# Regrouping of the GpSimd semaphore waits ahead of the gather and scatter DMAs in the routed expert loop

A Trainium2 kernel in raw Bass, reviewed for correctness before it was run.

## The reference

~~~python
import numpy as np
import jax
import jax.numpy as jnp
def _softmax(x, axis=-1):
    return jax.nn.softmax(x, axis=axis)
def _gelu(x):
    return jax.nn.gelu(x, approximate=True)
def _silu(x):
    return jax.nn.silu(x)
def _sigmoid(x):
    return jax.nn.sigmoid(x)
def _layernorm(x, axis=-1, eps=1e-05):
    m = jnp.mean(x, axis=axis, keepdims=True)
    v = jnp.var(x, axis=axis, keepdims=True)
    return (x - m) / jnp.sqrt(v + eps)
def _scatter_add(tgt, idx, src, axis=0):
    return tgt.at[idx].add(src)
def _segment_sum(src, seg, n):
    return jax.ops.segment_sum(src, seg, n)
kernel_name = 'mk_adaln_d1_jaxref_r8_c11021'
def setup_inputs(seed: int=0):
    np.random.seed(seed)
    _w = jnp.asarray
    def _L0_attn_setup():
        import jax, jax.numpy as jnp
        import numpy as np
        H = 4
        M = 64
        EPS = 1e-05
        CLAMP = 32.0
        def _rope(x):
            B, T, Hh, D = x.shape
            half = D // 2
            inv_freq = 1.0 / 10000.0 ** (jnp.arange(half, dtype=jnp.float32) / half)
            ang = jnp.arange(T, dtype=jnp.float32)[:, None] * inv_freq[None, :]
            cos = jnp.cos(ang)[None, :, None, :]
            sin = jnp.sin(ang)[None, :, None, :]
            x1, x2 = (x[..., :half], x[..., half:])
            return jnp.concatenate([x1 * cos - x2 * sin, x2 * cos + x1 * sin], axis=-1)
        def _forward(hidden_states, Wq, Wk, Wv, Wg, Wo, sk_w1, sk_w2, sk_b2, sv_w1, sv_w2, sv_b2, gnorm_w):
            x = hidden_states
            B, T, D = x.shape
            Dk = D // H
            Dv = D // H
            q = (x @ Wq).reshape(B, T, H, Dk)
            k = (x @ Wk).reshape(B, T, H, Dk)
            v = (x @ Wv).reshape(B, T, H, Dv)
            q = _rope(q)
            k = _rope(k)
            q = q.transpose(0, 2, 1, 3)
            k = k.transpose(0, 2, 1, 3)
            v = v.transpose(0, 2, 1, 3)
            sk = jnp.clip(x @ sk_w1 @ sk_w2 + sk_b2, -CLAMP, CLAMP).reshape(B, T, H, M).transpose(0, 2, 1, 3)
            sv = jnp.clip(x @ sv_w1 @ sv_w2 + sv_b2, -CLAMP, CLAMP).reshape(B, T, H, M).transpose(0, 2, 1, 3)
            scale = Dk ** (-0.5)
            mask = jnp.tril(jnp.ones((T, T), dtype=bool))
            wk = jnp.exp(sk)
            zk = jnp.cumsum(wk, axis=2)
            S = jnp.einsum('bhtd,bhsd->bhts', q, k)
            S = jnp.where(mask, S, 0.0)
            logits = jnp.einsum('bhts,bhsm->bhtm', S, wk) * scale / zk
            p = jax.nn.softmax(logits, axis=-1)
            wv = jnp.exp(sv)
            zv = jnp.cumsum(wv, axis=2)
            A = jnp.einsum('bhtm,bhsm->bhts', p / zv, wv)
            A = jnp.where(mask, A, 0.0)
            o = jnp.einsum('bhts,bhsd->bhtd', A, v)
            o = o.transpose(0, 2, 1, 3)
            g = (x @ Wg).reshape(B, T, H, Dv)
            on = o * jax.lax.rsqrt(jnp.mean(o * o, axis=-1, keepdims=True) + EPS) * gnorm_w
            o = on * g * jax.nn.sigmoid(g)
            return o.reshape(B, T, H * Dv) @ Wo
        key = jax.random.key(seed)
        ks = jax.random.split(key, 10)
        B, T, D = (2, 256, 128)
        low = 16
        def w(k, shape, s=0.02):
            return jax.random.normal(k, shape, dtype=jnp.float32) * s
        return {'hidden_states': jax.random.normal(ks[0], (B, T, D), dtype=jnp.float32), 'Wq': w(ks[1], (D, D)), 'Wk': w(ks[2], (D, D)), 'Wv': w(ks[3], (D, D)), 'Wg': w(ks[4], (D, D)), 'Wo': w(ks[5], (D, D)), 'sk_w1': w(ks[6], (D, low)), 'sk_w2': w(ks[7], (low, H * M)), 'sk_b2': jnp.zeros((H * M,), dtype=jnp.float32), 'sv_w1': w(ks[8], (D, low)), 'sv_w2': w(ks[9], (low, H * M)), 'sv_b2': jnp.zeros((H * M,), dtype=jnp.float32), 'gnorm_w': jnp.ones((D // H,), dtype=jnp.float32)}
    _L0_attn_in = _L0_attn_setup()
    def _L0_ffn_setup():
        import jax, jax.numpy as jnp
        import numpy as np
        EPS = 1e-05
        def _ln_stats(x):
            mu = jnp.mean(x, axis=-1, keepdims=True)
            var = jnp.mean((x - mu) ** 2, axis=-1, keepdims=True)
            return (x - mu) * jax.lax.rsqrt(var + EPS)
        B, S, H, I, E = (2, 256, 128, 512, 8)
        key = jax.random.key(seed)
        ks = jax.random.split(key, 8)
        inp = {'hidden_states': jax.random.normal(ks[0], (B, S, H), dtype=jnp.float32), 'router_ln_w': jnp.ones((H,), jnp.float32), 'router_ln_b': jnp.zeros((H,), jnp.float32), 'router_w': jax.random.normal(ks[1], (H, E), dtype=jnp.float32) * 0.02, 'router_b': jnp.zeros((E,), jnp.float32), 'exp_ln_w': jnp.ones((E, H), jnp.float32), 'exp_ln_b': jnp.zeros((E, H), jnp.float32), 'w1': jax.random.normal(ks[2], (E, H, I), dtype=jnp.float32) * 0.02, 'b1': jnp.zeros((E, I), jnp.float32), 'w2': jax.random.normal(ks[3], (E, I, H), dtype=jnp.float32) * 0.02, 'b2': jnp.zeros((E, H), jnp.float32), 'out_ln_w': jnp.ones((H,), jnp.float32), 'out_ln_b': jnp.zeros((H,), jnp.float32)}
        return inp
    _L0_ffn_in = _L0_ffn_setup()
    _L0_c = _w((lambda *s: np.random.randn(*s).astype(np.float32) * 0.05)(16, 128))
    _L0_wmod = _w((lambda *s: np.random.randn(*s).astype(np.float32) * 0.05)(128, 6 * 128) * 128 ** (-0.5))
    _d = {'L0_attn_hidden_states': _L0_attn_in['hidden_states'], 'L0_attn_Wq': _L0_attn_in['Wq'], 'L0_attn_Wk': _L0_attn_in['Wk'], 'L0_attn_Wv': _L0_attn_in['Wv'], 'L0_attn_Wg': _L0_attn_in['Wg'], 'L0_attn_Wo': _L0_attn_in['Wo'], 'L0_attn_sk_w1': _L0_attn_in['sk_w1'], 'L0_attn_sk_w2': _L0_attn_in['sk_w2'], 'L0_attn_sk_b2': _L0_attn_in['sk_b2'], 'L0_attn_sv_w1': _L0_attn_in['sv_w1'], 'L0_attn_sv_w2': _L0_attn_in['sv_w2'], 'L0_attn_sv_b2': _L0_attn_in['sv_b2'], 'L0_attn_gnorm_w': _L0_attn_in['gnorm_w'], 'L0_ffn_router_ln_w': _L0_ffn_in['router_ln_w'], 'L0_ffn_router_ln_b': _L0_ffn_in['router_ln_b'], 'L0_ffn_router_w': _L0_ffn_in['router_w'], 'L0_ffn_router_b': _L0_ffn_in['router_b'], 'L0_ffn_exp_ln_w': _L0_ffn_in['exp_ln_w'], 'L0_ffn_exp_ln_b': _L0_ffn_in['exp_ln_b'], 'L0_ffn_w1': _L0_ffn_in['w1'], 'L0_ffn_b1': _L0_ffn_in['b1'], 'L0_ffn_w2': _L0_ffn_in['w2'], 'L0_ffn_b2': _L0_ffn_in['b2'], 'L0_ffn_out_ln_w': _L0_ffn_in['out_ln_w'], 'L0_ffn_out_ln_b': _L0_ffn_in['out_ln_b'], 'L0_c': _L0_c, 'L0_wmod': _L0_wmod}
    _x0 = _d['L0_attn_hidden_states']
    _d['L0_attn_hidden_states'] = jax.random.normal(jax.random.fold_in(jax.random.key(seed), 1), (16, 256, 128), dtype=_x0.dtype)
    del _x0
    return _d
def reference(L0_attn_hidden_states, L0_attn_Wq, L0_attn_Wk, L0_attn_Wv, L0_attn_Wg, L0_attn_Wo, L0_attn_sk_w1, L0_attn_sk_w2, L0_attn_sk_b2, L0_attn_sv_w1, L0_attn_sv_w2, L0_attn_sv_b2, L0_attn_gnorm_w, L0_ffn_router_ln_w, L0_ffn_router_ln_b, L0_ffn_router_w, L0_ffn_router_b, L0_ffn_exp_ln_w, L0_ffn_exp_ln_b, L0_ffn_w1, L0_ffn_b1, L0_ffn_w2, L0_ffn_b2, L0_ffn_out_ln_w, L0_ffn_out_ln_b, L0_c, L0_wmod):
    def _L0_attn_ref(hidden_states, Wq, Wk, Wv, Wg, Wo, sk_w1, sk_w2, sk_b2, sv_w1, sv_w2, sv_b2, gnorm_w):
        import jax, jax.numpy as jnp
        import numpy as np
        H = 4
        M = 64
        EPS = 1e-05
        CLAMP = 32.0
        def _rope(x):
            B, T, Hh, D = x.shape
            half = D // 2
            inv_freq = 1.0 / 10000.0 ** (jnp.arange(half, dtype=jnp.float32) / half)
            ang = jnp.arange(T, dtype=jnp.float32)[:, None] * inv_freq[None, :]
            cos = jnp.cos(ang)[None, :, None, :]
            sin = jnp.sin(ang)[None, :, None, :]
            x1, x2 = (x[..., :half], x[..., half:])
            return jnp.concatenate([x1 * cos - x2 * sin, x2 * cos + x1 * sin], axis=-1)
        def _forward(hidden_states, Wq, Wk, Wv, Wg, Wo, sk_w1, sk_w2, sk_b2, sv_w1, sv_w2, sv_b2, gnorm_w):
            x = hidden_states
            B, T, D = x.shape
            Dk = D // H
            Dv = D // H
            q = (x @ Wq).reshape(B, T, H, Dk)
            k = (x @ Wk).reshape(B, T, H, Dk)
            v = (x @ Wv).reshape(B, T, H, Dv)
            q = _rope(q)
            k = _rope(k)
            q = q.transpose(0, 2, 1, 3)
            k = k.transpose(0, 2, 1, 3)
            v = v.transpose(0, 2, 1, 3)
            sk = jnp.clip(x @ sk_w1 @ sk_w2 + sk_b2, -CLAMP, CLAMP).reshape(B, T, H, M).transpose(0, 2, 1, 3)
            sv = jnp.clip(x @ sv_w1 @ sv_w2 + sv_b2, -CLAMP, CLAMP).reshape(B, T, H, M).transpose(0, 2, 1, 3)
            scale = Dk ** (-0.5)
            mask = jnp.tril(jnp.ones((T, T), dtype=bool))
            wk = jnp.exp(sk)
            zk = jnp.cumsum(wk, axis=2)
            S = jnp.einsum('bhtd,bhsd->bhts', q, k)
            S = jnp.where(mask, S, 0.0)
            logits = jnp.einsum('bhts,bhsm->bhtm', S, wk) * scale / zk
            p = jax.nn.softmax(logits, axis=-1)
            wv = jnp.exp(sv)
            zv = jnp.cumsum(wv, axis=2)
            A = jnp.einsum('bhtm,bhsm->bhts', p / zv, wv)
            A = jnp.where(mask, A, 0.0)
            o = jnp.einsum('bhts,bhsd->bhtd', A, v)
            o = o.transpose(0, 2, 1, 3)
            g = (x @ Wg).reshape(B, T, H, Dv)
            on = o * jax.lax.rsqrt(jnp.mean(o * o, axis=-1, keepdims=True) + EPS) * gnorm_w
            o = on * g * jax.nn.sigmoid(g)
            return o.reshape(B, T, H * Dv) @ Wo
        return _forward(hidden_states, Wq, Wk, Wv, Wg, Wo, sk_w1, sk_w2, sk_b2, sv_w1, sv_w2, sv_b2, gnorm_w)
    def _L0_ffn_ref(hidden_states, router_ln_w, router_ln_b, router_w, router_b, exp_ln_w, exp_ln_b, w1, b1, w2, b2, out_ln_w, out_ln_b):
        import jax, jax.numpy as jnp
        import numpy as np
        EPS = 1e-05
        def _ln_stats(x):
            mu = jnp.mean(x, axis=-1, keepdims=True)
            var = jnp.mean((x - mu) ** 2, axis=-1, keepdims=True)
            return (x - mu) * jax.lax.rsqrt(var + EPS)
        K = 2
        x = hidden_states
        xhat = _ln_stats(x)
        router_logits = (xhat * router_ln_w + router_ln_b) @ router_w + router_b
        routing_weights, selected = jax.lax.top_k(router_logits, K)
        routing_weights = jax.nn.softmax(routing_weights, axis=-1)
        xn = xhat[None] * exp_ln_w[:, None, None, :] + exp_ln_b[:, None, None, :]
        h = jnp.einsum('ebsh,ehi->ebsi', xn, w1) + b1[:, None, None, :]
        h = jax.nn.gelu(h, approximate=False)
        eo = jnp.einsum('ebsi,eih->ebsh', h, w2) + b2[:, None, None, :]
        eo = jnp.moveaxis(eo, 0, 2)
        gathered = jnp.take_along_axis(eo, selected[..., None], axis=2)
        combined = jnp.sum(routing_weights[..., None] * gathered, axis=2)
        return _ln_stats(combined) * out_ln_w + out_ln_b
    x = L0_attn_hidden_states
    mod = (_silu(L0_c) @ L0_wmod).reshape(L0_c.shape[0], 6, 1, -1)
    sa, ca, ga, sb, cb, gb = (mod[:, 0], mod[:, 1], mod[:, 2], mod[:, 3], mod[:, 4], mod[:, 5])
    ga = (2 * (ga >= 0) - 1) * jnp.maximum(jnp.abs(ga), 0.25)
    gb = (2 * (gb >= 0) - 1) * jnp.maximum(jnp.abs(gb), 0.25)
    h = _layernorm(x, axis=-1) * (1 + ca) + sa
    x = x + ga * _L0_attn_ref(h, L0_attn_Wq, L0_attn_Wk, L0_attn_Wv, L0_attn_Wg, L0_attn_Wo, L0_attn_sk_w1, L0_attn_sk_w2, L0_attn_sk_b2, L0_attn_sv_w1, L0_attn_sv_w2, L0_attn_sv_b2, L0_attn_gnorm_w)
    h = _layernorm(x, axis=-1) * (1 + cb) + sb
    x = x + gb * _L0_ffn_ref(h, L0_ffn_router_ln_w, L0_ffn_router_ln_b, L0_ffn_router_w, L0_ffn_router_b, L0_ffn_exp_ln_w, L0_ffn_exp_ln_b, L0_ffn_w1, L0_ffn_b1, L0_ffn_w2, L0_ffn_b2, L0_ffn_out_ln_w, L0_ffn_out_ln_b)
    return x
_drawn_inputs = setup_inputs
def setup_inputs(seed=0):
    import zlib
    import numpy as np
    out = dict(_drawn_inputs(seed))
    spreads = {'L0_attn_sk_b2': (0.0, 0.8),
     'L0_attn_sv_b2': (0.0, 0.8),
     'L0_attn_gnorm_w': (1.0, 0.6),
     'L0_ffn_router_ln_w': (1.0, 0.2),
     'L0_ffn_router_ln_b': (0.0, 0.1),
     'L0_ffn_router_b': (0.0, 0.1),
     'L0_ffn_exp_ln_w': (1.0, 0.6),
     'L0_ffn_exp_ln_b': (0.0, 0.662),
     'L0_ffn_b1': (0.0, 0.1),
     'L0_ffn_b2': (0.0, 0.1),
     'L0_ffn_out_ln_w': (1.0, 0.2),
     'L0_ffn_out_ln_b': (0.0, 0.339)}
    factors = {'L0_attn_Wq': 8.0,
     'L0_attn_Wk': 8.0,
     'L0_attn_Wv': 2.851,
     'L0_attn_Wg': 2.966,
     'L0_attn_Wo': 2.755,
     'L0_attn_sk_w1': 8.0,
     'L0_attn_sk_w2': 8.0,
     'L0_attn_sv_w1': 8.0,
     'L0_attn_sv_w2': 8.0}
    for name, (base, spread) in spreads.items():
        noise = np.random.default_rng([zlib.crc32(name.encode()), seed]).standard_normal(out[name].shape)
        drawn = base * np.exp(spread * noise) if base else spread * noise
        out[name] = jnp.asarray(drawn.astype(out[name].dtype))
    for name, factor in factors.items():
        out[name] = (out[name] * factor).astype(out[name].dtype)
    return out
~~~

## The kernel before

This version passed the check below.

Parts that the change does not touch are left out, as marked.

~~~python
import numpy as np
from contextlib import ExitStack
import concourse.bass as bass
from concourse import mybir
F32 = mybir.dt.float32
BF16 = mybir.dt.bfloat16
U32 = mybir.dt.uint32
ACT = mybir.ActivationFunctionType
ALU = mybir.AluOpType
AX = mybir.AxisListType
P = 128
NB = 16
T = 256
D = 128
H = 4
HD = D // H
M = 64
LOW = 16
NE = 8
FF = 512
NC = FF // P
NT = NB * T // P
EPS = 1e-5
CLAMP = 32.0
UNROLL = 4
PEEL = 4
LAST_LAG = 4
def build(nc, inp, out, debug=None):
    with ExitStack() as ctx:
        def sb(name, shape, dt=F32):
            return ctx.enter_context(nc.sbuf_tensor(name, shape, dt))
        def sem(name):
            return ctx.enter_context(nc.semaphore(name))
        banks = [ctx.enter_context(nc.psum_tensor(f"bank{i}", [P, 512], F32)) for i in range(8)]
# ... lines 35 to 54 left out
        mod_dram = nc.dram_tensor("mod_dram", [NB, 4 * D], F32, kind="Internal").ap()
        R_LNW, R_LNB, R_RW, R_RB, R_GN, R_C, R_B1 = 0, 8, 16, 17, 18, 32, 48
        NROW = R_B1 + NE * NC
        GA, SB_, CB, GB = 0, 1, 2, 3
# ... lines 59 to 62 left out
        xhat_dram = nc.dram_tensor("xhat_dram", [P * NT, D], F32, kind="Internal").ap()
# ... lines 64 to 103 left out
        S = {n: sem(n) for n in names}
# ... lines 105 to 161 left out
        N_W = 15
        @block.gpsimd
        def _(pool):
            def gate_step(a, k):
                need(pool, "sig_rdy", a)
                nc.gpsimd.tensor_tensor(gate[:, k, :], g_sb[:, k % 2, :], eg[:, k % 2, :], ALU.mult).then_inc(S["gate_rdy"], 1)
            nc.gpsimd.memset(ident[:], 1.0).then_inc(S["set_pool"], 1)
            nc.gpsimd.memset(headmean[:], 1.0 / HD).then_inc(S["set_pool"], 1)
            nc.gpsimd.memset(halves[:], -0.5).then_inc(S["set_pool"], 1)
            nc.gpsimd.memset(headmask[:], 1.0).then_inc(S["set_pool"], 1)
            pool.wait_ge(S["set_pool"], 4)
            nc.gpsimd.affine_select(out=ident[:], in_=ident[:], compare_op=ALU.is_equal, fill=0.0, base=0,
                                    pattern=[[-1, P]], channel_multiplier=1).then_inc(S["set_pool"], 1)
            for n, hm in enumerate((headmean[:].rearrange("p (h c) -> p h c", h=H), headmask[:])):
                w = hm.shape[2]
                nc.gpsimd.affine_select(out=hm, in_=hm, compare_op=ALU.is_ge, fill=0.0, base=0,
                                        pattern=[[-HD, H], [0, w]], channel_multiplier=1).then_inc(S["set_pool"], 1)
                pool.wait_ge(S["set_pool"], 6 + 2 * n)
                nc.gpsimd.affine_select(out=hm, in_=hm, compare_op=ALU.is_ge, fill=0.0, base=HD - 1,
                                        pattern=[[HD, H], [0, w]], channel_multiplier=-1).then_inc(S["set_pool"], 1)
            def iteration(i, k):
                a, b, c, e, d = i, i - 1, i - 2, i - 3, i - 4
                kb, kc, ke, kd = (k - 1) % 4, (k - 2) % 4, (k - 3) % 4, (k - 4) % 4
                if live(a):
                    need(pool, "ve1_rdy", a)
                    nc.gpsimd.tensor_tensor(rs1[:], ve1[:], halves[:], ALU.pow).then_inc(S["rstd1_rdy"], 1)
                if live(b):
                    gate_step(b, kb)
                if live(c):
                    pool.wait_ge(S[f"modb_ld{kc}"], slot_loads(c, kc))
                    if isinstance(c, int) and c == 0:
                        pool.wait_ge(S["vec_rdy"], 2)
                    need(pool, "out_mm", c - 2)
                    nc.gpsimd.tensor_tensor(Wob[:, kc % 2, :], Wog[:], modb[:, kc, GA * D:(GA + 1) * D],
                                            ALU.mult).then_inc(S["wob_rdy"], 1)
                if live(e):
                    need(pool, "ve2_rdy", e)
                    nc.gpsimd.tensor_tensor(rs2[:], ve2[:], halves[:], ALU.pow).then_inc(S["rstd2_rdy"], 1)
                if live(b):
                    need_apart(pool, "s_copied", b)
                    causal(S_sb, "s_masked")
                if live(a):
                    need(pool, "ropemul_rdy", a)
                    need(pool, "s_mm", a - 2)
                    nc.gpsimd.tensor_tensor(qT[:], rot[:, k % 2, 0, :], rot[:, k % 2, 1, :], ALU.add).then_inc(S["q_rdy"], 1)
                    need_apart(pool, "q_rdy", a)
                    for h in range(H):
                        nc.gpsimd.tensor_scalar(Qx[:, k % 2, h, :], qT[:], headmask[:, h, 0:1], 1.0, ALU.mult, ALU.mult)
                    nc.gpsimd.tensor_tensor(kT[:, k % 2, :], rot[:, k % 2, 2, :], rot[:, k % 2, 3, :],
                                            ALU.add).then_inc(S["rope_rdy"], 1)
                if live(e):
                    need(pool, "ve3_rdy", e)
                    nc.gpsimd.tensor_tensor(rs3[:], ve3[:], halves[:], ALU.pow).then_inc(S["rstd3_rdy"], 1)
                if live(c):
                    need_apart(pool, "a_copied", c)
                    causal(A_sb, "a_masked")
                if live(a):
                    need_apart(pool, "eg_rdy", a)
                    nc.gpsimd.tensor_scalar(eg[:, k % 2, :], eg[:, k % 2, :], 1e18, 0.0, ALU.min, ALU.max).then_inc(S["egc_rdy"], 1)
                if live(b):
                    need(pool, "rsum_rdy", b)
                    for tile in range(2):
                        v = lgs[:, kb % 2, tile, :].rearrange("p (h m) -> p h m", h=H)
                        last = nc.gpsimd.tensor_tensor(v, v, rsum[:, tile, :].unsqueeze(2).broadcast_to([P, H, M]), ALU.mult)
                    last.then_inc(S["pnorm_rdy"], 1)
            def causal(buf, name):
# ... lines 228 to 232 left out
                last.then_inc(S[name], 1)
            pipeline(pool, iteration)
        @block.scalar
        def _(act):
# ... lines 237 to 513 left out
                    need(pe, "wob_rdy", e)
                    for tile in range(2):
                        last = mm(b7[:, tile * D:(tile + 1) * D], onT[:, ke % 2, tile * P:(tile + 1) * P], Wob[:, ke % 2, :],
                                  start=True, stop=True)
                    last.then_inc(S["out_mm"], 1)
                if live(c):
                    need(pe, "pnorm_rdy", c)
                    need(pe, "rsln_rdy", c - 1)
                    for pair in range(2):
                        for tile in range(2):
                            last = tp(b6[:, pair * T + tile * P:pair * T + (tile + 1) * P],
                                      lgs[:, kc % 2, tile, pair * P:(pair + 1) * P], ident[:])
                    last.then_inc(S["pT_tp"], 1)
                if live(b):
                    need(pe, "rope_rdy", b)
                    need(pe, "a_copied", b - 2)
                    kk = kT[:, kb % 2, :]
                    for n in range(2):
                        mm(banks[n][:], kk[:, 0:P], Qx[:, kb % 2, 2 * n:2 * n + 2, :], start=True, stop=True)
                    mm(banks[2][:], kk[:, P:T], Qx[:, kb % 2, :, P:T], start=True, stop=True).then_inc(S["s_mm"], 1)
                if live(d):
                    need(pe, "xhat_rdy", d)
                    need(pe, "wk_tok_rdy", b)
                    if isinstance(d, int):
                        need(pe, "rlog_rdy", d - 1)
                    for tile in range(2):
                        last = tp(b3[:, T + tile * P:T + (tile + 1) * P], xhat[:, kd % 2, tile, :], ident[:])
                    last.then_inc(S["xhatT_tp"], 1)
                if live(a):
                    need(pe, "xn_rdy", a)
                    need(pe, "wk_tok_rdy", b)
                    for tile in range(2):
                        last = tp(b3[:, tile * P:(tile + 1) * P], xn[:, k % 2, tile, :], ident[:])
                    last.then_inc(S["xT_tp"], 1)
                    need(pe, "hT_rdy", a)
                    need(pe, "wexp_rdy", a - 1)
                    hh = hT[:, k % 2, :]
                    for bank, w, wr in ((b4, Wq, Wqr), (b5, Wk, Wkr)):
                        mm(bank[:, 0:T], w[:], hh, start=True, stop=True)
                        last = mm(bank[:, T:2 * T], wr[:], hh, start=True, stop=True)
                    last.then_inc(S["qk_mm"], 1)
                if live(d):
                    need(pe, "xhatT_rdy", d)
                    for tile in range(2):
                        last = mm(b3[:, T + tile * NE:T + (tile + 1) * NE], xhatT[:, kd % 2, tile * P:(tile + 1) * P], routwg[:],
                                  start=True, stop=True)
                    last.then_inc(S["rlog_mm"], 1)
                if live(a):
                    need(pe, "xhatT_rdy", d)
                    for tile in range(2):
                        last = mm(b3[:, tile * D:(tile + 1) * D], hT[:, k % 2, tile * P:(tile + 1) * P], Wv[:], start=True, stop=True)
                    last.then_inc(S["v_mm"], 1)
                if live(b):
                    need(pe, "s_masked", b)
                    need(pe, "wk_tok_rdy", b)
                    need(pe, "x1_rdy", e)
                    for pair in range(2):
                        for ch in range(2):
                            for half in range(2):
                                h = 2 * pair + half
                                w = wk_tok[:, kb % 2, ch, h * M:(h + 1) * M]
                                o = b7[half * M:(half + 1) * M, pair * T + ch * P:(pair + 1) * T]
                                r = S_sb[:, pair, half * T:(half + 1) * T] if ch == 0 else \
                                    S_sb[:, 2, h * P:(h + 1) * P]
                                last = mm(o, w, r, start=ch == 0, stop=ch == 1)
                    last.then_inc(S["lg_mm"], 1)
                if live(c):
                    need(pe, "px_rdy", c)
                    need(pe, "s_copied", b)
                    for pair in range(2):
                        mm(banks[pair][:], wvT[:, kc, pair, 0:P], Px[:, kc % 2, 2 * pair:2 * pair + 2, :], start=True, stop=True)
                        last = mm(banks[2][:, pair * T:(pair + 1) * T], wvT[:, kc, pair, P:T],
                                  Px[:, kc % 2, 2 * pair:2 * pair + 2, P:T], start=True, stop=True)
                    last.then_inc(S["a_mm"], 1)
                if live(a):
                    need(pe, "v_rdy", a)
                    need(pe, "rlog_rdy", d)
                    mm(b3[0:2 * LOW, T:2 * T], low1[:], hT[:, k % 2, :], start=True, stop=True)
                    mm(b3[:, 0:T], Wg[:], hT[:, k % 2, :], start=True, stop=True).then_inc(S["glt_mm"], 1)
                if live(b):
                    need(pe, "lg2_rdy", b)
                    need(pe, "px_rdy", c)
                    for tile in range(2):
                        for pair in range(2):
                            last = tp(b6[:, tile * T + pair * P:tile * T + (pair + 1) * P],
                                      lg2[:, kb % 2, pair, tile * P:(tile + 1) * P], ident[:])
                    last.then_inc(S["lgtok_tp"], 1)
                if live(c):
                    need(pe, "a_masked", c)
                    need(pe, "lg2_rdy", b)
                    need(pe, "x1_rdy", e)
                    for ch in range(2):
                        for h in range(H):
                            r = A_sb[:, h // 2, (h % 2) * T:(h % 2 + 1) * T] if ch == 0 else A_sb[:, 2, h * P:(h + 1) * P]
                            last = mm(b7[h * HD:(h + 1) * HD, ch * P:T], v_tok[:, kc, ch, h * HD:(h + 1) * HD], r,
                                      start=ch == 0, stop=ch == 1)
                    last.then_inc(S["oT_mm"], 1)
                if live(a):
                    need(pe, "lT_rdy", a)
                    need(pe, "ropemul_rdy", a)
                    for n in range(4):
                        last = mm((b4, b5)[n // 2][:, (n % 2) * T:(n % 2 + 1) * T], low2[:, n, :], lT[:, k % 2, :], start=True, stop=True)
                    last.then_inc(S["skv_mm"], 1)
                if live(c):
                    need(pe, "sq_rdy", c)
                    need(pe, "lgsub_rdy", b)
                    need(pe, "px_rdy", c)
                    mm(b6[:, 0:T], headmean[:], sq[:], start=True, stop=True).then_inc(S["ms_mm"], 1)
            pipeline(pe, iteration)
        ctx.close()
        ctx = outer
        NC2 = 2 * NT
        STEPS = 8
        NS = -(-(NC2 + NE - 1) // STEPS) * STEPS
        NROUND = NS // STEPS
        LAG_T, LAG_U, LAG_D = 3, 4, 5
        RING = 4
        GROUP = 4
        NG = NT // GROUP
        I32 = mybir.dt.int32
        b1T = sb("b1T", [P, NE * NC])
        b2b = sb("b2b", [P, NE, D])
        olw, olb = sb("olw", [P, D]), sb("olb", [P, D])
        gbb = sb("gbb", [P, NB, D])
        outw = sb("outw", [P, NB, D])
        iota_e = sb("iota_e", [P, NE])
        iota_lo = sb("iota_lo", [P, P])
        iota_hi = sb("iota_hi", [P, NS])
        dest1 = sb("dest1", [P, NC2])
        spare = sb("spare", [P, NS])
        upper = sb("upper", [P, P])
        top, topi = sb("top", [P, NT, 8]), sb("topi", [P, NT, 8], U32)
        topf = sb("topf", [P, NT, 2])
        pw = sb("pw", [P, NT, 4])
        onehot = sb("onehot", [P, NE, NC2])
        tot = sb("tot", [P, NE, NC2])
        cum = sb("cum", [P, NE, NC2])
        ones_c = sb("ones_c", [P, NE * NC2])
        cnt = sb("cnt", [P, NE]); cnt_i = sb("cnt_i", [P, NE], I32); ntile = sb("ntile", [P, NE]); tend = sb("tend", [P, NE])
        shift = sb("shift", [P, NE])
        slot_f = sb("slot_f", [P, NC2]); slot_i = sb("slot_i", [P, NC2], I32)
        hi_i = sb("hi_i", [P, NC2], I32); lo_i = sb("lo_i", [P, NC2], I32)
        hi_f = sb("hi_f", [P, NC2]); lo_f = sb("lo_f", [P, NC2])
        ohlo = sb("ohlo", [P, NC2, P]); ohhi = sb("ohhi", [P, NC2, NS])
        past = sb("past", [P, NE - 1, NS])
        exp_f = sb("exp_f", [P, NS]); exp_i = sb("exp_i", [P, NS], I32)
        code = sb("code", [P, NS]); empty = sb("empty", [P, NS])
        idx = sb("idx", [P, NS, 2], U32)
        idxr = sb("idxr", [P, STEPS, 2], U32)
        xg = sb("xg", [P, RING, D])
        xgT = sb("xgT", [P, 2, P])
        w1c = sb("w1c", [P, 2, FF]); b1c = sb("b1c", [P, 2, NC])
        hid = sb("hid", [P, 2, NC, P])
        y = sb("y", [P, RING, D])
        ROWS = P * NC2 + P * NS
        y_dram = nc.dram_tensor("y_dram", [ROWS, D], F32, kind="Internal").ap()
        yk = sb("yk", [P, 3, GROUP, 2, D])
        y0 = sb("y0", [P, 2, GROUP, D])
        acc = sb("acc", [P, 2, GROUP, D])
        st4, mv4, ve4, rs4 = sb("st4", [P, GROUP, 6]), sb("mv4", [P, 2, GROUP, 2]), sb("ve4", [P, GROUP]), sb("rs4", [P, GROUP])
        halves4 = sb("halves4", [P, GROUP])
        yn = sb("yn", [P, GROUP, D]); yo = sb("yo", [P, GROUP, D])
        names = """f_ld f_ops f_w1 f_b1mm f_b1 f_iota f_s0 f_s f_oh f_count slot_rdy inv_rdy inv_mm idx_set f_fin
            idxr_rdy gath0 gath1 gath2 gath3 tile_tp xgT_rdy w1c_rdy up_mm hid_rdy down_mm y_rdy scat0 scat1 scat2 scat3
            yk_ld0 yk_ld1 yk_ld2 y0_rdy acc_rdy st4_rdy mv4_rdy ve4_rdy rs4_rdy yn_rdy yo_rdy out_rdy out_st""".split()
        S.update({n: sem(n) for n in names})
        block = ctx.enter_context(nc.Block())
        up_bank, down_bank, tile_bank = banks[0:2], banks[2:4], banks[4:6]
        NF_OPS = 3
        def need_tile(eng, name, n, k):
            if isinstance(n, int) and not 0 <= n * STEPS + k < NS:
                return
            eng.wait_ge(S[name], n * STEPS + k + 1)
        def need_ring(eng, name, n, k):
            if isinstance(n, int) and not 0 <= n * STEPS + k < NS:
                return
            eng.wait_ge(S[f"{name}{k % RING}"], (n * (STEPS // RING) + k // RING + 1) * 16)
        def has_tile(n, k):
            return not isinstance(n, int) or 0 <= n * STEPS + k < NS
        def tiles(eng, step):
            for k in range(STEPS):
                step(0, k)
            with eng.Fori(1, NROUND) as n:
                for k in range(STEPS):
                    step(n, k)
            for k in range(LAG_D + 1):
                step(NROUND, k)
        def groups(eng, step, lag):
            step(0, True)
            with eng.Fori(1, NG) as g:
                step(g, True)
            if lag:
                step(NG, False)
        @block.sync
        def _(sp):
            sp.dma_start(b2b[:], inp["b2"].rearrange("e d -> (e d)").partition_broadcast(P).rearrange("p (e d) -> p e d", e=NE)).then_inc(S["f_ld"], 16)
            sp.dma_start(olw[:], inp["out_ln_w"].partition_broadcast(P)).then_inc(S["f_ld"], 16)
            sp.dma_start(olb[:], inp["out_ln_b"].partition_broadcast(P)).then_inc(S["f_ld"], 16)
            sp.dma_start(gbb[:], mod_dram[:, GB * D:(GB + 1) * D].partition_broadcast(P)).then_inc(S["f_ld"], 16)
            for r in range(RING):
                sp.wait_ge(S[f"scat{r}"], 16 * (NS // RING))
            yv = y_dram[0:P * NC2, :].rearrange("(p g c) d -> p g (c d)", p=P, g=NG)
            ov = out.rearrange("b (c p) d -> p (b c) d", p=P)
            def load(g, r):
                sp.dma_start(yk[:, r, :, :, :].rearrange("p t k d -> p (t k d)"), yv[:, g, :]).then_inc(S[f"yk_ld{r}"], 16)
            for g in range(NG):
                if g >= 3:
                    sp.wait_ge(S["acc_rdy"], g - 2)
                load(g, g % 3)
            for g in range(NG):
                sp.wait_ge(S["out_rdy"], g + 1)
                sp.dma_start(ov[:, g * GROUP:(g + 1) * GROUP, :], x_sb[:, g * GROUP:(g + 1) * GROUP, :]).then_inc(S["out_st"], 16)
            sp.wait_ge(S["out_st"], 16 * NG)
        @block.gpsimd
        def _(pool):
            small = dict(allow_small_or_imprecise_dtypes=True)
            nc.gpsimd.iota(iota_e[:], pattern=[[1, NE]], base=0, channel_multiplier=0, **small)
            nc.gpsimd.iota(iota_lo[:], pattern=[[1, P]], base=0, channel_multiplier=0, **small)
            nc.gpsimd.iota(iota_hi[:], pattern=[[1, NS]], base=0, channel_multiplier=0, **small)
            nc.gpsimd.iota(dest1[:], pattern=[[1, NC2]], base=1, channel_multiplier=NC2, **small)
            nc.gpsimd.iota(spare[:], pattern=[[P, NS]], base=P * NC2 + 1, channel_multiplier=1, **small)
            nc.gpsimd.memset(ones_c[:], 1.0)
            nc.gpsimd.memset(upper[:], 1.0).then_inc(S["f_iota"], 1)
            pool.wait_ge(S["f_iota"], 1)
            nc.gpsimd.affine_select(out=upper[:], in_=upper[:], compare_op=ALU.is_ge, fill=0.0, base=-1,
                                    pattern=[[1, P]], channel_multiplier=-1)
            nc.gpsimd.memset(halves4[:], -0.5).then_inc(S["f_iota"], 1)
            for r in range(2):
                pool.wait_ge(S[f"xhat_st{r}"], 16 * NB // 2)
            def step(n, k):
                if has_tile(n, k):
                    need_tile(pool, "tile_tp", n, k - RING)
                    need_tile(pool, "idxr_rdy", n, k)
                    pool.wait_ge(S["f_iota"], 2)
                    nc.gpsimd.indirect_dma_start(xg[:, k % RING, :], None, xhat_dram,
                                                 bass.IndirectOffsetOnAxis(idxr[:, k, 0:1], 0)).then_inc(S[f"gath{k % RING}"], 16)
                if has_tile(n, k - LAG_D):
                    need_tile(pool, "y_rdy", n, k - LAG_D)
                    pool.wait_ge(S["f_iota"], 2)
                    kk = (k - LAG_D) % STEPS
                    nc.gpsimd.indirect_dma_start(y_dram, bass.IndirectOffsetOnAxis(idxr[:, kk, 1:2], 0),
                                                 y[:, kk % RING, :], None).then_inc(S[f"scat{kk % RING}"], 16)
            tiles(pool, step)
            with pool.Fori(0, NG) as g:
                pool.wait_ge(S["ve4_rdy"], g + 1)
                nc.gpsimd.tensor_tensor(rs4[:], ve4[:], halves4[:], ALU.pow).then_inc(S["rs4_rdy"], 1)
        @block.scalar
        def _(act):
            act.wait_ge(S["f_s0"], 1)
            nc.scalar.activation(pw[:, :, 1], pw[:, :, 0], ACT.Exp).then_inc(S["f_s"], 1)
            act.wait_ge(S["f_b1"], 1)
            def step(n, k):
                if has_tile(n, k - LAG_U):
                    r = (k - LAG_U) % 2
                    need_tile(act, "w1c_rdy", n, k - LAG_U)
                    need_tile(act, "down_mm", n, k - LAG_U - 2)
                    need_tile(act, "up_mm", n, k - LAG_U)
                    for j in range(NC):
                        last = nc.scalar.activation(hid[:, r, j, :], up_bank[r][:, j * P:(j + 1) * P], ACT.Gelu, bias=b1c[:, r, j:j + 1])
                    last.then_inc(S["hid_rdy"], 1)
            tiles(act, step)
            for g in range(NG):
                act.wait_ge(S[f"yk_ld{g % 3}"], 16 * (g // 3 + 1))
                if g >= 2:
                    act.wait_ge(S["acc_rdy"], g - 1)
                for t in range(GROUP):
                    last = nc.scalar.activation(y0[:, g % 2, t, :], yk[:, g % 3, t, 0, :], ACT.Copy, scale=pw[:, g * GROUP + t, 2:3])
                last.then_inc(S["y0_rdy"], 1)
        @block.vector
        def _(dve):
            n_ops = [0]
            def link(ins):
                n_ops[0] += 1
                ins.then_inc(S["f_ops"], 1)
                dve.wait_ge(S["f_ops"], n_ops[0])
            tt, ts = nc.vector.tensor_tensor, nc.vector.tensor_scalar
            dve.wait_ge(S["ld_ffn"], 32)
            dve.wait_ge(S["f_b1mm"], 1)
            tt(b1T[:], banks[6][:, 0:NE * NC], vecT[:, R_B1:R_B1 + NE * NC], ALU.add)
            tt(rbias[:], banks[7][:, 0:NE], rbias[:], ALU.add).then_inc(S["f_b1"], 1)
            for e in range(NE):
                last = ts(w1s[:, e, :], w1s[:, e, :], vecT[:, R_LNW + e:R_LNW + e + 1], None, ALU.mult)
            last.then_inc(S["f_w1"], 1)
            dve.wait_ge(S["f_b1"], 1)
            link(tt(rlog[:], rlog[:], rbias[:].unsqueeze(1).broadcast_to([P, NT, NE]), ALU.add))
            for j in range(NT):
                last = nc.vector.max(top[:, j, :], rlog[:, j, :])
            link(last)
            for j in range(NT):
                last = nc.vector.max_index(topi[:, j, :], top[:, j, :], rlog[:, j, :])
            link(last)
            tt(pw[:, :, 0], top[:, :, 1], top[:, :, 0], ALU.subtract).then_inc(S["f_s0"], 1)
            link(nc.vector.tensor_copy(topf[:], topi[:, :, 0:2]))
            dve.wait_ge(S["f_iota"], 2)
            tt(onehot[:].rearrange("p e (t k) -> p e t k", k=2), iota_e[:].unsqueeze(2).unsqueeze(3).broadcast_to([P, NE, NT, 2]),
               topf[:].unsqueeze(1).broadcast_to([P, NE, NT, 2]), ALU.is_equal).then_inc(S["f_oh"], 1)
            dve.wait_ge(S["f_s"], 1)
            link(ts(pw[:, :, 2], pw[:, :, 1], 1.0, None, ALU.add))
            link(nc.vector.reciprocal(pw[:, :, 2], pw[:, :, 2]))
            link(tt(pw[:, :, 3], pw[:, :, 1], pw[:, :, 2], ALU.mult))
            dve.wait_ge(S["f_count"], 2)
            link(nc.vector.tensor_copy(tot[:], banks[1][:].rearrange("p (e c) -> p e c", e=NE)))
            link(nc.vector.tensor_tensor_scan(cum[:].rearrange("p e c -> p (e c)"), ones_c[:], tot[:].rearrange("p e c -> p (e c)"), 0.0, ALU.mult, ALU.add))
            nc.vector.tensor_copy(cnt[:, 0:1], cum[:, 0, NC2 - 1:NC2])
            link(tt(cnt[:, 1:NE], cum[:, 1:NE, NC2 - 1], cum[:, 0:NE - 1, NC2 - 1], ALU.subtract))
            link(ts(cnt_i[:], cnt[:], float(P - 1), None, ALU.add))
            link(ts(cnt_i[:], cnt_i[:], 7, None, ALU.logical_shift_right))
            link(nc.vector.tensor_copy(ntile[:], cnt_i[:]))
            link(nc.vector.tensor_tensor_scan(tend[:], ones_c[:, 0:NE], ntile[:], 0.0, ALU.mult, ALU.add))
            link(tt(shift[:], tend[:], ntile[:], ALU.subtract))
            link(ts(shift[:], shift[:], float(P), None, ALU.mult))
            link(tt(shift[:], shift[:], cum[:, :, NC2 - 1], ALU.subtract))
            link(tt(shift[:], shift[:], cnt[:], ALU.add))
            link(tt(cum[:], cum[:], tot[:], ALU.subtract))
            link(tt(cum[:], cum[:], banks[0][:].rearrange("p (e c) -> p e c", e=NE), ALU.add))
            link(tt(cum[:], cum[:], shift[:].unsqueeze(2).broadcast_to([P, NE, NC2]), ALU.add))
            link(tt(tot[:], cum[:], onehot[:], ALU.mult))
            link(nc.vector.tensor_reduce(slot_f[:], tot[:].rearrange("p e c -> p c e"), AX.X, ALU.add))
            link(nc.vector.tensor_copy(slot_i[:], slot_f[:]))
            link(ts(hi_i[:], slot_i[:], 7, None, ALU.logical_shift_right))
            link(ts(lo_i[:], slot_i[:], P - 1, None, ALU.bitwise_and))
            nc.vector.tensor_copy(hi_f[:], hi_i[:])
            link(nc.vector.tensor_copy(lo_f[:], lo_i[:]))
            for c in range(NC2):
                ts(ohlo[:, c, :], iota_lo[:], lo_f[:, c:c + 1], None, ALU.is_equal)
                ts(ohhi[:, c, :], iota_hi[:], hi_f[:, c:c + 1], dest1[:, c:c + 1], ALU.is_equal, ALU.mult).then_inc(S["slot_rdy"], 1)
            link(tt(past[:], iota_hi[:].unsqueeze(1).broadcast_to([P, NE - 1, NS]), tend[:, 0:NE - 1].unsqueeze(2).broadcast_to([P, NE - 1, NS]), ALU.is_ge))
            link(nc.vector.tensor_reduce(exp_f[:], past[:].rearrange("p e s -> p s e"), AX.X, ALU.add))
            nc.vector.tensor_copy(exp_i[:], exp_f[:])
            dve.wait_ge(S["inv_mm"], 1)
            link(ts(empty[:], banks[2][:, 0:NS], 1.0, None, ALU.is_lt))
            link(tt(code[:], empty[:], spare[:], ALU.mult))
            link(tt(code[:], code[:], banks[2][:, 0:NS], ALU.add))
            link(ts(idx[:, :, 1], code[:], -1.0, None, ALU.add))
            link(ts(idx[:, :, 0], idx[:, :, 1], 1, None, ALU.logical_shift_right))
            link(ts(idx[:, :, 0], idx[:, :, 0], P * NT - 1, None, ALU.min))
            nc.vector.memset(ve4[:], 1.0).then_inc(S["idx_set"], 1)
            dve.wait_ge(S["idx_set"], 1)
            dve.wait_ge(S["f_ld"], 64)
            def expert_of(n, k):
                if isinstance(n, int):
                    j = n * STEPS + k
                    return dve.value_load(exp_i[0:1, j:j + 1], min_val=0, max_val=NE - 1)
                return dve.value_load(exp_i[0:1, bass.ds(n * STEPS + k, 1)], min_val=0, max_val=NE - 1)
            def step(n, k):
                if has_tile(n, k):
                    need_ring(dve, "scat", n, k - STEPS)
                    nc.vector.tensor_copy(idxr[:, k, :], idx[:, bass.ds(n * STEPS + k, 1), :].squeeze(1)).then_inc(S["idxr_rdy"], 1)
                if has_tile(n, k - LAG_T):
                    kk = k - LAG_T
                    e = expert_of(n, kk)
                    need_tile(dve, "hid_rdy", n, kk - 2)
                    nc.vector.tensor_copy(w1c[:, kk % 2, :], w1s[:, bass.ds(e, 1), :].squeeze(1))
                    nc.vector.tensor_copy(b1c[:, kk % 2, :], b1T[:, bass.ds(e * NC, NC)]).then_inc(S["w1c_rdy"], 1)
                    need_tile(dve, "tile_tp", n, kk)
                    nc.vector.tensor_copy(xgT[:, kk % 2, :], tile_bank[kk % 2][:, 0:P]).then_inc(S["xgT_rdy"], 1)
                if has_tile(n, k - LAG_D):
                    kk = k - LAG_D
                    e = expert_of(n, kk)
                    need_ring(dve, "scat", n, kk - RING)
                    need_tile(dve, "down_mm", n, kk)
                    tt(y[:, kk % RING, :], down_bank[kk % 2][:, 0:D], b2b[:, bass.ds(e, 1), :].squeeze(1), ALU.add).then_inc(S["y_rdy"], 1)
            tiles(dve, step)
            tt(outw[:], gbb[:], olw[:].unsqueeze(1).broadcast_to([P, NB, D]), ALU.mult)
            tt(gbb[:], gbb[:], olb[:].unsqueeze(1).broadcast_to([P, NB, D]), ALU.mult).then_inc(S["f_fin"], 1)
            dve.wait_ge(S["f_fin"], 1)
            xv = x_sb[:].rearrange("p (b c) d -> p b c d", c=2)
            tt(xv, xv, gbb[:].unsqueeze(2).broadcast_to([P, NB, 2, D]), ALU.add).then_inc(S["f_fin"], 1)
            dve.wait_ge(S["f_fin"], 2)
            for g in range(NG + 1):
                if g < NG:
                    dve.wait_ge(S["y0_rdy"], g + 1)
                    for t in range(GROUP):
                        last = nc.vector.scalar_tensor_tensor(out=acc[:, g % 2, t, :], in0=yk[:, g % 3, t, 1, :], scalar=pw[:, g * GROUP + t, 3:4],
                                                              in1=y0[:, g % 2, t, :], op0=ALU.mult, op1=ALU.add)
                    last.then_inc(S["acc_rdy"], 1)
                if g >= 1:
                    dve.wait_ge(S["rs4_rdy"], g)
                    for t in range(GROUP):
                        last = ts(yn[:, t, :], acc[:, (g - 1) % 2, t, :], mv4[:, (g - 1) % 2, t, 0:1], rs4[:, t:t + 1], ALU.subtract, ALU.mult)
                    last.then_inc(S["yn_rdy"], 1)
                if g < NG:
                    dve.wait_ge(S["acc_rdy"], g + 1)
                    for t in range(GROUP):
                        last = nc.vector.bn_stats(st4[:, t, :], acc[:, g % 2, t, :])
                    last.then_inc(S["st4_rdy"], 1)
                if g >= 1:
                    dve.wait_ge(S["yn_rdy"], g)
                    b0 = (g - 1) * GROUP // 2
                    v = lambda a: a.rearrange("p (b c) d -> p b c d", c=2)
# ... lines 904 to 916 left out
        def _(pe):
# ... lines 918 to 934 left out
            def step(n, k):
                if has_tile(n, k - LAG_T):
                    kk = k - LAG_T
                    need_tile(pe, "xgT_rdy", n, kk - 2)
                    need_ring(pe, "gath", n, kk)
                    nc.tensor.transpose(tile_bank[kk % 2][:, 0:P], xg[:, kk % RING, :], ident[:]).then_inc(S["tile_tp"], 1)
                if has_tile(n, k - LAG_U):
                    kk = k - LAG_U
                    need_tile(pe, "hid_rdy", n, kk - 2)
                    need_tile(pe, "xgT_rdy", n, kk)
                    for j in range(NC):
                        last = mm(up_bank[kk % 2][:, j * P:(j + 1) * P], w1c[:, kk % 2, j * P:(j + 1) * P], xgT[:, kk % 2, :], start=True, stop=True)
                    last.then_inc(S["up_mm"], 1)
                if has_tile(n, k - LAG_D):
                    kk = k - LAG_D
                    if isinstance(n, int):
                        e = pe.value_load(exp_i[0:1, n * STEPS + kk:n * STEPS + kk + 1], min_val=0, max_val=NE - 1)
                    else:
                        e = pe.value_load(exp_i[0:1, bass.ds(n * STEPS + kk, 1)], min_val=0, max_val=NE - 1)
                    need_tile(pe, "y_rdy", n, kk - 2)
                    need_tile(pe, "hid_rdy", n, kk)
                    for j in range(NC):
                        last = mm(down_bank[kk % 2][:, 0:D], hid[:, kk % 2, j, :], w2s[:, bass.ds(e, 1), j, :].squeeze(1), start=j == 0, stop=j == NC - 1)
                    last.then_inc(S["down_mm"], 1)
            tiles(pe, step)
_INS = dict(x="L0_attn_hidden_states", Wq="L0_attn_Wq", Wk="L0_attn_Wk", Wv="L0_attn_Wv", Wg="L0_attn_Wg", Wo="L0_attn_Wo",
# ... lines 961 to 965 left out
def rope_tables():
# ... lines 967 to 970 left out
    return (np.ascontiguousarray(np.tile(np.concatenate([cos, cos]), (H, 1))),
            np.ascontiguousarray(np.tile(np.concatenate([-sin, sin]), (H, 1))))
def kernel(**inputs):
# ... lines 974 to 978 left out
    aps = {n: nc.dram_tensor(f"in_{n}", a.shape, F32, kind="ExternalInput").ap() for n, a in arrays.items()}
    out = nc.dram_tensor("out", [NB, T, D], F32, kind="ExternalOutput").ap()
# ... lines 981 to 984 left out
~~~

## The change

The GpSimd step of the expert pipeline issues one indirect gather of token rows and one indirect scatter of results per tile. The change collects the three waits both DMAs need (`tile_tp`, `idxr_rdy`, `y_rdy`) at the top of the step. A one-element memset of `waited` then serves as the instruction that stands behind those waits. The two DMAs follow it directly, and the always-satisfied `f_iota` waits in front of each are dropped.

~~~diff
--- before.py
+++ after.py
@@ -660,8 +660,9 @@
         code = sb("code", [P, NS]); empty = sb("empty", [P, NS])
         idx = sb("idx", [P, NS, 2], U32)
         idxr = sb("idxr", [P, STEPS, 2], U32)
         xg = sb("xg", [P, RING, D])
+        waited = sb("waited", [1, 1])
         xgT = sb("xgT", [P, 2, P])
         w1c = sb("w1c", [P, 2, FF]); b1c = sb("b1c", [P, 2, NC])
         hid = sb("hid", [P, 2, NC, P])
         y = sb("y", [P, RING, D])
@@ -740,18 +741,17 @@
             nc.gpsimd.memset(halves4[:], -0.5).then_inc(S["f_iota"], 1)
             for r in range(2):
                 pool.wait_ge(S[f"xhat_st{r}"], 16 * NB // 2)
             def step(n, k):
+                kk = (k - LAG_D) % STEPS
+                need_tile(pool, "tile_tp", n, k - RING)
+                need_tile(pool, "idxr_rdy", n, k)
+                need_tile(pool, "y_rdy", n, k - LAG_D)
+                nc.gpsimd.memset(waited[:], 0.0)
                 if has_tile(n, k):
-                    need_tile(pool, "tile_tp", n, k - RING)
-                    need_tile(pool, "idxr_rdy", n, k)
-                    pool.wait_ge(S["f_iota"], 2)
                     nc.gpsimd.indirect_dma_start(xg[:, k % RING, :], None, xhat_dram,
                                                  bass.IndirectOffsetOnAxis(idxr[:, k, 0:1], 0)).then_inc(S[f"gath{k % RING}"], 16)
                 if has_tile(n, k - LAG_D):
-                    need_tile(pool, "y_rdy", n, k - LAG_D)
-                    pool.wait_ge(S["f_iota"], 2)
-                    kk = (k - LAG_D) % STEPS
                     nc.gpsimd.indirect_dma_start(y_dram, bass.IndirectOffsetOnAxis(idxr[:, kk, 1:2], 0),
                                                  y[:, kk % RING, :], None).then_inc(S[f"scat{kk % RING}"], 16)
             tiles(pool, step)
             with pool.Fori(0, NG) as g:
~~~

## The check

The check is the build for the chip, then a run in the instruction-level simulator with its race detector on. The run must end, and the outputs must be finite and agree with the reference within bounds. The ways it can end:

A. it passes
B. a data race: two accesses to the same memory (SBUF, PSUM or DRAM) that nothing orders, a PSUM bank conflict among them
C. a semaphore race: a wait that different increments can meet, or an increment or clear that is not ordered with a wait and can change what the wait sees
D. deadlock or hang: instructions wait on each other for ever, whether the build finds the cycle, the simulator stops, or the run times out
E. NaN or inf turns up in an output or on the way
F. wrong values: finite, but they differ from the reference by more than the check allows
G. a read of memory that was never written or still holds another tile's data, or an access out of bounds
H. the build refuses the kernel: no space, an operand or instruction that the hardware rules do not allow, or a check of the builder such as low-precision accumulation
I. the chip stops the program with an error

## The review, before the run

**Pool waits and deadlock.** Let s be the absolute tile number. Pool step s now needs `tile_tp(s-4)`, `idxr_rdy(s)` and `y_rdy(s-5)` before gather s, where gather s previously did not wait for `y_rdy`.
- `y_rdy(s-5)` is produced in DVE step s. That step also needs `scat(s-8)` and `scat(s-9)`, issued in Pool steps s-3 and s-4.
- DVE step s also needs `tile_tp(s-3)`, for which PE waits on `gath(s-3)`, again Pool step s-3.
- `down_mm(s-5)` follows that transpose and needs `hid_rdy(s-5)`, from ACT step s-1.
- Nothing on this path needs gather s or scatter s-5, so there is no cycle.

**Counts at the edges.** NC2 = 64, so NS = 72 and NROUND = 9.
- In round 0, `need_tile` returns for negative indices.
- In the `Fori` body n ≥ 1, so the smallest target is 8-5+1 = 4.
- In the tail, `tile_tp` is now waited on for k = 0..3 with targets 69..72. PE makes 72 increments, so all are reached.
- `idxr_rdy` is out of range in the tail and is skipped.
- `y_rdy` targets are 68..72 for k = 0..4. At k = 5 there is no wait and no DMA, only a harmless memset.

**Dropped `f_iota` wait.** It was the only Pool wait on `f_iota` after `nc.gpsimd.memset(halves4[:], -0.5)`, and `halves4` is read later by the `pow` on the same engine.
- DVE executes `dve.wait_ge(S["f_iota"], 2)` before it produces any `idxr_rdy` or `ve4_rdy`.
- Pool waits on both, and the final loop waits `ve4_rdy` before every `pow`. The memset is therefore still ordered before the read.
- The gather's other input, `xhat_dram`, keeps its `xhat_st` waits.

**Buffers of the DMAs.**
- `xg[:, k % RING, :]` is rewritten only after `tile_tp(s-4)`.
- `y` and `idxr` are protected by the DVE's unchanged `scat` waits.
- Every gather and scatter is ordered by at least what ordered it before. `kk = (k - LAG_D) % STEPS` is unchanged.

**DMA semaphores.** `gath{r}` has one gather in flight: gather s+4 follows `tile_tp(s)`, which followed `gath(s)`. `scat{r}` has one scatter in flight, because `y_rdy(s+4)` follows the DVE's wait for `scat(s)`.

**The new `waited` tile (least trust).** It is written by 78 memsets with no increment between them, and nothing reads it.
- No semaphore orders memset s before memset s+1, so only in-order execution on Pool does.
- The Trainium skill's "GPSIMD Engine Reference" says consecutive Pool instructions do not synchronise different cores. The danger it names is a read of another core's partitions. Here every write hits partition 0, which belongs to one core, with the same constant.
- The passing kernel already relies on same-engine order without a semaphore for a write after a read: `tt(outw[:], gbb[:], ...)` followed by `tt(gbb[:], gbb[:], ...)`. That is not the same as write after write, so some risk of a reported race remains.

**DMA behind the memset.** If the last wait is carried by the memset, the DMA must not overtake it. The same skill page places descriptor generation for GpSimd DMAs on the Q7 cores, reached through the in-order Pool queue. If the checker instead treats DMA issue as separate sequencer work, the gather would race with the `idxr` copy or the scatter with `y`. This is the second doubt.

**Space and operands.** The visible phase-two tiles come to about 125 KB per partition, plus roughly 75 KB estimated for `x_sb`, `w1s`, `w2s` and smaller survivors. The Trainium skill's "SBUF — State Buffer" gives about 208 KiB usable. A `[1, 1]` fp32 tile fits and keeps later tiles 4-byte aligned. Register-valued waits before a Pool compute instruction already occur in the `rs4` loop.

**Numerics.** Unchanged.

Chances: A 0.77, B 0.12, C 0.02, D 0.02, E 0.01, F 0.01, G 0.02, H 0.03, I 0.00.

Forecast: A.

## The result

The version failed with a data race.

~~~text
RaceCondition: Single-core race (core 0)
WRITE(waited) without proper synchronization with prior op WRITE(waited) which is Pool instruction #312, but this WRITE is only synchronized with Pool instructions through #311.
Prior Instruction I-2646 :  PL Memset wait:S[idxr_rdy]>=1 out=[dt.float32@waited_set:[[1, 1], [1, 1]]] mode=Const constant=0 
Current Instruction I-2651 :  PL Memset wait:S[idxr_rdy]>=2 out=[dt.float32@waited_set:[[1, 1], [1, 1]]] mode=Const constant=0 
~~~

## The repair

A later version passed the same check. Against the failing version:

~~~diff
--- before.py
+++ after.py
@@ -668,19 +668,19 @@
         y = sb("y", [P, RING, D])
         ROWS = P * NC2 + P * NS
         y_dram = nc.dram_tensor("y_dram", [ROWS, D], F32, kind="Internal").ap()
         yk = sb("yk", [P, 3, GROUP, 2, D])
         y0 = sb("y0", [P, 2, GROUP, D])
         acc = sb("acc", [P, 2, GROUP, D])
         st4, mv4, ve4, rs4 = sb("st4", [P, GROUP, 6]), sb("mv4", [P, 2, GROUP, 2]), sb("ve4", [P, GROUP]), sb("rs4", [P, GROUP])
         halves4 = sb("halves4", [P, GROUP])
         yn = sb("yn", [P, GROUP, D]); yo = sb("yo", [P, GROUP, D])
-        names = """f_ld f_ops f_w1 f_b1mm f_b1 f_iota f_s0 f_s f_oh f_count slot_rdy inv_rdy inv_mm idx_set f_fin
+        names = """f_ld f_ops f_w1 f_b1mm f_b1 f_iota f_s0 f_s f_oh f_count slot_rdy inv_rdy inv_mm idx_set f_fin waits_done
             idxr_rdy gath0 gath1 gath2 gath3 tile_tp xgT_rdy w1c_rdy up_mm hid_rdy down_mm y_rdy scat0 scat1 scat2 scat3
             yk_ld0 yk_ld1 yk_ld2 y0_rdy acc_rdy st4_rdy mv4_rdy ve4_rdy rs4_rdy yn_rdy yo_rdy out_rdy out_st""".split()
         S.update({n: sem(n) for n in names})
         block = ctx.enter_context(nc.Block())
         up_bank, down_bank, tile_bank = banks[0:2], banks[2:4], banks[4:6]
         NF_OPS = 3
         def need_tile(eng, name, n, k):
             if isinstance(n, int) and not 0 <= n * STEPS + k < NS:
                 return
@@ -740,19 +740,21 @@
                                     pattern=[[1, P]], channel_multiplier=-1)
             nc.gpsimd.memset(halves4[:], -0.5).then_inc(S["f_iota"], 1)
             for r in range(2):
                 pool.wait_ge(S[f"xhat_st{r}"], 16 * NB // 2)
             def step(n, k):
                 kk = (k - LAG_D) % STEPS
                 need_tile(pool, "tile_tp", n, k - RING)
                 need_tile(pool, "idxr_rdy", n, k)
                 need_tile(pool, "y_rdy", n, k - LAG_D)
-                nc.gpsimd.memset(waited[:], 0.0)
+                if has_tile(n, k):
+                    need_tile(pool, "waits_done", n, k - 1)
+                    nc.gpsimd.tensor_tensor(waited[:], halves4[0:1, 0:1], halves4[0:1, 0:1], ALU.mult).then_inc(S["waits_done"], 1)
                 if has_tile(n, k):
                     nc.gpsimd.indirect_dma_start(xg[:, k % RING, :], None, xhat_dram,
                                                  bass.IndirectOffsetOnAxis(idxr[:, k, 0:1], 0)).then_inc(S[f"gath{k % RING}"], 16)
                 if has_tile(n, k - LAG_D):
                     nc.gpsimd.indirect_dma_start(y_dram, bass.IndirectOffsetOnAxis(idxr[:, kk, 1:2], 0),
                                                  y[:, kk % RING, :], None).then_inc(S[f"scat{kk % RING}"], 16)
             tiles(pool, step)
             with pool.Fori(0, NG) as g:
                 pool.wait_ge(S["ve4_rdy"], g + 1)
~~~

## Which parts matter

Each of these was run through the same check:

- only the part of the repair at lines 677 to 677 (from `names = """f_ld f_ops f_w1 f_b1mm f_b1 f_iota f_s0 f_s f_oh f_count sl`) of the failing version: failed with a data race, as before

## Why

**The fault.** The cause is one new line in the Pool step, `nc.gpsimd.memset(waited[:], 0.0)`. It runs on every step, always writes the same four bytes, and carries no `then_inc`. Apart from waits and loop control, Pool issues only the step's DMAs before the next execution, and that execution waits for no increment that comes after this one.

**The two instructions in the message.** `need_tile` waits for `n * STEPS + k + 1`.
- The prior memset has `wait:S[idxr_rdy]>=1`, which is n = 0, k = 0.
- The current one has `wait:S[idxr_rdy]>=2`, which is n = 0, k = 1.

At both steps `tile_tp` (k - 4) and `y_rdy` (k - 5) have negative indices, so `need_tile` returns without a wait. The race is between the first two executions of the line.

**What the second memset knows.** Its only new wait is on `idxr_rdy`, which DVE increments. DVE reached that point after `dve.wait_ge(S["f_iota"], 2)`, so the wait orders the memset after the Pool work up to `nc.gpsimd.memset(halves4[:], -0.5)`. Nothing DVE had waited for by then comes after the first `waited` memset, and that memset itself signals nothing. This fits the report that the write is "only synchronized with Pool instructions through #311" while the prior write is #312. That #311 is the `halves4` memset is inferred, since the numbering is not printed. Being next to each other on the same engine did not count as order for the checker.

**What removes it.** The repair's step code does three things.
- `.then_inc(S["waits_done"], 1)` makes each write's completion visible.
- `need_tile(pool, "waits_done", n, k - 1)` makes the write at step s wait for the count s, which is the completion of write s-1. At s = 0 the index is -1 and nothing is waited for. At s = 71 the target is 71, and 71 increments precede it.
- `if has_tile(n, k):` limits the write to 72 steps. Without it, tail step k = 1 would ask for index 72, `need_tile` would return, and that write would again be unordered (not run).

Adding `waits_done` to `names` creates the semaphore. The run of that part alone failed with a data race as before, so the name does not cure anything by itself. The step lines index `S["waits_done"]`, so they need it.

**Cure or silence.** The order is real: each write now waits for the one before it. No output depended on it, because nothing reads `waited` and every write stored 0.0.

**Not settled.** The replacement of the memset by `tensor_tensor` on `halves4` was not run apart from the wait and the increment. The ordering argument does not need it, and a guarded memset with the same wait and increment should be ordered equally (not run). The failing run stopped at the second execution, so it says nothing about later steps. The repaired version keeps the regrouped waits and the dropped `f_iota` waits and passes, so neither of those is the fault.

## On a chip

To the two writes only the checker objects, as far as the code and pages show: every write stores the same 0.0 and nothing reads `waited`, so even swapped writes would change no result. The Trainium skill's "GPSIMD Engine Reference" gives partition 0 to one Q7 core, which starts an instruction after finishing its share of the one before. No chip run is shown, and nothing here shows whether a chip holds a GpSimd DMA behind a memset that carries its wait.

## The review in hindsight

The review found the exact place and named it as deserving the least trust, but forecast A and gave B only 0.12. The step that went wrong follows its own correct sentence, "No semaphore orders memset s before memset s+1, so only in-order execution on Pool does." It then lowered the doubt with "every write hits partition 0, which belongs to one core, with the same constant". That answers whether the chip would compute something wrong. For these two writes the check asked whether a semaphore orders them.

The precedent it used was a write after a read, the two `tt` lines on `gbb`, and it admitted that this "is not the same as write after write".

Closer evidence stood in the Pool code. Between the memset of `upper` and the `affine_select` over it stands `pool.wait_ge(S["f_iota"], 1)`. Between the two `affine_select` calls on `hm` stands `pool.wait_ge(S["set_pool"], 6 + 2 * n)`. Both are same-engine pairs on the same bytes, the second instruction also reading what the first wrote, and both are separated by a semaphore. The new memset had no increment for any such wait to use.

The counts, the absence of a deadlock, and the safety of dropping `f_iota` agree with the repaired version's pass.

## What to carry to other kernels

When a dummy instruction is added to carry waits, treat its output as a real buffer. If it runs more than once on Pool, as here, each write needs a semaphore path or an explicit drain after the write before, even though both are on one engine and even if nothing reads the value. If neither the write nor a later compute instruction on its engine increments a semaphore before the next write, check where such a path could start. Count the chain at the loop's ends too, because a helper that skips out-of-range indices also drops the ordering wait there.
